# A change to a kernel

A Trainium2 kernel in raw Bass. Each change is traced through the code before it is run; then its result is given, and at the end why.

## The inputs

From the reference program:

~~~python
kernel_name = 'mk_conv_preact_d2_conv_nchw192_r2_4ca40f'
~~~

The reference program's inputs, by name, type and shape:

~~~text
x: float32 [4, 96, 128, 128]
L0_conv_ln_w: float32 [96]
L0_conv_ln_b: float32 [96]
L0_conv_q_w: float32 [96, 96]
L0_conv_q_dw: float32 [96, 1, 3, 3]
L0_conv_kv_w: float32 [48, 96]
L0_conv_kv_dw: float32 [48, 1, 3, 3]
L0_conv_proj_w: float32 [96, 96]
L0_conv_temperature: float32 [8, 1, 1]
L1_conv_w1: float32 [96, 96, 1, 1]
L1_conv_w3: float32 [96, 96, 3, 3]
L1_conv_w5: float32 [96, 96, 5, 5]
L1_conv_wd: float32 [96, 96, 3, 3]
L1_conv_wf: float32 [96, 384, 1, 1]
~~~

## The kernel

This version passes the check below. Parts that the changes do not touch are left out, as marked.

~~~python
from contextlib import ExitStack
import concourse.bass as bass
from concourse import mybir
def build_program(nc, x, ln_w, ln_b, q_w, q_dw, kv_w, kv_dw, proj_w, temperature, w1, w3, w5, wd, wf, out):
    f32, f16, bf16, i32 = mybir.dt.float32, mybir.dt.float16, mybir.dt.bfloat16, mybir.dt.int32
    ALU = mybir.AluOpType
    ACT = mybir.ActivationFunctionType
    AX = mybir.AxisListType
    B, C, H, W = x.shape
    P = 128
    HEADS, GROUPS = 8, 32
    CG = C // GROUPS
    KV = kv_w.shape[0]
    KC = KV // 2
    HD = C // HEADS
    CO = C + KV
    QK = C + KC
    EPS = 1e-5
    BANK = 512
    AR = BANK // W
    AT = H // AR
    AD = 4
    NP = CO + C
    DC = 6
    DK = CO // DC
    DM = 3 * DC
    BW = 129
    GR = 8
    GS = H // GR
    VP = 32
    LR = 8
    LS = H // LR
    XL = LR * W // BANK
    UG = 4
    TAPS = 25
    YSCALE = 32.0
    WTOP = 2048.0
    OR = 3
    BPU = 4
    UR = OR * BPU
    UNITS = -(-H // UR)
    LASTB = -(-(H - (UNITS - 1) * UR) // OR)
    LASTR = H - (UNITS - 1) * UR
    HC = W // 2
    PC = HC + 2
    RW = 2 * PC
    NPT = 5
    PLAIN = NPT * RW
    BLK = PLAIN + NPT * PC
    PART = 2 * (RW + PC)
    PARTS = ((0, 2 * RW, PART), (PART, PART + 3 * RW, BLK))
    plain_at = lambda p: (p - 3) * RW if p > 2 else PART + p * RW
    sum_at = lambda p: 2 * RW + (p - 3) * PC if p > 2 else PART + 3 * RW + p * PC
    YR = UR + 2
    SLOTS = 2 * (BPU + 1)
    KIND_TAPS = (2, 3, 3)
    KIND_AT = (0, 2, 5)
    PLANE_AT = (None, 0, PC)
    POINTS = (4, 3, 1, 0, 2)
    SECOND = {0: 5, 1: 6, 3: 7, 4: 8}
    NRT = 9
    NLOW = NPT + 2 * NRT
    BANKS = ((0, 2, 4, 6, 0), (2, 4, 0, 6, 2))
    KCOL = 256
    unit_blocks = lambda u: LASTB if u == UNITS - 1 else BPU
    ctx = ExitStack()
    with ctx:
        def sb(name, shape, dt=f32):
            return ctx.enter_context(nc.sbuf_tensor(name, shape, dt))
        START = 4
        counted = []
        def sem(name):
            counted.append(ctx.enter_context(nc.semaphore(name)))
            return counted[-1]
        def plain_sem(name):
            return ctx.enter_context(nc.semaphore(name))
        X = sb("X", [C, H * W])
        WORK = CO * H
        region = sb("region", [P, 26478])
        Q = region[:, 0:WORK].rearrange("p (c h) -> p c h", c=CO)
# ... lines 81 to 87 left out
        FOLDED_AT = (2 * 8 * NRT + NLOW) * C // 2 - 5 * 5 * C
        folded = W32[:, FOLDED_AT:].rearrange("p (y n) -> p y n", y=5)
        proj = sb("proj", [C, NP])
        V = sb("V", [P, 3, 3 * CO])
# ... lines 92 to 101 left out
        ps = ctx.enter_context(nc.psum_tensor("ps", [P, 8, BANK], f32))
# ... lines 103 to 111 left out
        T = work[:, 1940:1940 + 2 * DM * BW].rearrange("p (i m x) -> p i m x", i=2, m=DM)
        vT = work[:, 1940:1940 + AT * P]
        S = work[:, 0:2 * GR * QK].rearrange("p (i r c) -> p i r c", i=2, r=GR)
        vs = work[:, 6040:6040 + 2 * GR * VP].rearrange("p (i r c) -> p i r c", i=2, r=GR)
        Qf = region[:, 0:WORK]
        RING = SLOTS * BLK
        ring = lambda k: region[:, k * RING // 2:(k + 1) * RING // 2].bitcast(f16).rearrange("p (s e) -> p s e", e=BLK)
        hi, hi2, lo = (ring(k) for k in range(3))
        LOW_AT = 3 * RING // 2
        CSUM_AT = LOW_AT + BPU * BLK // 2
        PLN_AT = CSUM_AT + BPU * NPT * PC
        Y2_AT = PLN_AT + BPU * PLAIN
        ACC_AT = Y2_AT + YR * RW
        OB_AT = ACC_AT + 3 * UR * HC
# ... lines 126 to 130 left out
        YF = 5 * OR + 2
        assert LOWF_AT + 5 * BLK // 2 <= PLNF_AT and Y2F_AT + YF * RW <= OB_AT + UR * W
        def buffers(u):
            nb = 5 if u == 0 else unit_blocks(u)
            low_at, pln_at, y2_at, cs_at = (LOWF_AT, PLNF_AT, Y2F_AT, Y2F_AT) if u == 0 else (LOW_AT, PLN_AT, Y2_AT, CSUM_AT)
            low = region[0:C, low_at:low_at + nb * BLK // 2].bitcast(f16).rearrange("p (k e) -> p k e", e=BLK)
            pln = f32at(pln_at, nb * PLAIN).rearrange("p (k e) -> p k e", e=PLAIN)
            y2 = f32at(y2_at, (OR * nb + 2) * RW).rearrange("p (r e) -> p r e", e=RW)
            if u == 0:
                cs = [f32at(at, 5 * n * PC).rearrange("p (k e) -> p k e", k=5) for at, n in ((Y2F_AT + YF * RW, 2), (Y2F_AT, 3))]
            else:
                whole = f32at(cs_at, nb * NPT * PC).rearrange("p (k e) -> p k e", k=nb)
                cs = [whole[:, :, 3 * PC:], whole[:, :, 0:3 * PC], whole]
            return nb, low, pln, y2, cs
        def new_slots(u, i):
            return (0, 5) if u == 0 else (5 * i + 1, 5 * i + 1 + unit_blocks(u))
# ... lines 147 to 165 left out
        def col(i, n=C):
            return small[0:n, i:i + 1]
        LNW, LNB, TEMP, MEAN, VAR, MG, DEV, VG, RSTD, SA, SBI, AMAX, POW, WSC, OSC, DIAG, RN, NMX, DEN, RDEN, RES0 = range(21)
        GMAX, FMAX = 25, 26
        SUM, SQ, SHIFT, SPARE, MEAN2, NSH = 31, 32, 33, 34, 35, 36
        OSC_MHALF, OSC_MSIXTH, OSC_SIXTH, OSC_THIRD, OSC_THIRDS, OSC_HALF = range(37, 43)
        OSCS = ((OSC, 1.0), (OSC_MHALF, -0.5), (OSC_MSIXTH, -1.0 / 6), (OSC_SIXTH, 1.0 / 6), (OSC_THIRD, 1.0 / 3),
                (OSC_THIRDS, 2.0 / 3), (OSC_HALF, 0.5))
        def pair(name):
            return [sem(name + "0"), sem(name + "1")]
# ... lines 176 to 186 left out
        s_st = sem("image_vector_steps")
# ... lines 188 to 208 left out
        s_bn = sem("tile_statistics")
        s_xs = sem("x1_tile_sums")
        s_nl = [sem("next_rows_staged%d" % j) for j in range(3)]
        s_ns = sem("next_rows_summed")
        s_nsh = sem("next_shift")
        s_y2 = sem("normed_rows")
        s_zero = sem("zero_rows")
        s_pl = sem("row_planes")
        s_eta = sem("neighbour_differences")
        s_h = sem("high_parts")
        s_l = sem("low_parts")
        s_ext = pair("parts_placed")
        s_extlo = pair("low_parts_placed")
        s_dup = pair("shared_block_copied")
        s_firstp = pair("first_unit_placed")
        EXT, EXTLO, DUP, FIRSTP = 2 * 16, 8 * 16, 6 * 16, 7 * 16
        NPLACES = 14
        s_cv = sem("convolved_point")
        s_t1 = sem("first_point_copied")
        s_acc = sem("output_steps")
        s_res = sem("residual_added")
        s_out = sem("output_written")
        NPL, NH, NL, NCV, NACC = 8, 8, 4, 5, 9
        s_wt = plain_sem("weights_placed")
        NLOADS = 13
        N_RES, N_AMAX, N_GMAX, N_WSC = 7, 8, 10, 14
        N_COPIES = 4
        N_TURNED = 3 * (3 + 2)
        N_SPLIT = 12 + NRT * 6 + 1
        NPOOL = 17
        N_MEAN, N_VG, N_AFF = 1, 4, 7
        N_PRE, N_PPRE = 7, 2
        N_DIAG, N_SCALED, N_NMX, N_ATT, N_MBLK = 4, 6, 9, 11, 12
        SETS = AT // 4
        N_MEAN2 = N_MBLK + 3
        N_VG2, N_AFF2 = N_MEAN2 + 6, N_MEAN2 + 9
        N_MEANN = N_AFF2 + 3
        N_VGN, N_AFFN = N_MEANN + 6, N_MEANN + 9
        NST, NPST = N_AFFN, 6
        block = ctx.enter_context(nc.Block())
        class Steps:
            def __init__(self, s, base=0):
                self.s, self.base, self.n = s, base, 0
            def done(self, ins):
                ins.then_inc(self.s, 1)
                self.n += 1
            def value(self):
                return self.base + self.n
        @block.sync
        def _(sync):
# ... lines 259 to 281 left out
            def stage_rows(b, c, j, free):
                sync.wait_ge(s_ns, b * AT + free + START)
                sync.dma_start(stage[j], x[bass.ds((b + 1) % B, 1), :, c * AR:(c + 1) * AR, :]
                               .rearrange("o c h w -> (o c) (h w)")).then_inc(s_nl[j], 16)
            def place_weights():
                sync.wait_ge(s_split, N_SPLIT)
                places = [(wh[C:P], wh[0:32]), (wl[C:P], wh[32:64])]
                for q in range(2):
# ... lines 290 to 296 left out
                for dst, src in places:
                    sync.dma_start(dst, src).then_inc(s_wt, 16)
                assert len(places) == NPLACES
            def place_groups(signal, dst, low, at, m, k, part):
                x, z, end = PARTS[part]
                last = z - x
                sync.dma_start(dst[64:96, :, x:z - 2], low[64:96, :, x + 2:z]).then_inc(signal, 16)
                sync.dma_start(lo[64:96, at:at + m, z:end], low[64:96, k:k + m, z:end]).then_inc(signal, 16)
                sync.dma_start(lo[96:P, at:at + m, z:end - 1], low[64:96, k:k + m, z + 1:end]).then_inc(signal, 16)
            def place_first(b, part):
                low = buffers(0)[1]
                x, end = PARTS[part][0], PARTS[part][2]
                signal = s_firstp[part]
                sync.wait_ge(s_l, b * UNITS * NL + 2 * part + 2 + START)
                sync.dma_start(hi[C:P, 0:5, x:end], low[0:32, :, x:end]).then_inc(signal, 16)
                sync.dma_start(hi2[C:P, 0:5, x:end], low[32:64, :, x:end]).then_inc(signal, 16)
                sync.dma_start(lo[0:32, 0:5, x:end], low[64:96, :, x:end]).then_inc(signal, 16)
                sync.dma_start(lo[32:64, 0:5, x:end - 1], low[64:96, :, x + 1:end]).then_inc(signal, 16)
                place_groups(signal, lo[:, 0:5], low, 0, BPU, 1, part)
            def place_low(b, u):
                i = u % 2
                nb, low = buffers(u)[0:2]
                a, e = new_slots(u, i)
                flat = lambda t: t.rearrange("p s e -> p (s e)")
                sync.wait_ge(s_l, (b * UNITS + u + 1) * NL + START)
                sync.dma_start(flat(hi[C:P, a:e]), flat(low[0:32])).then_inc(s_ext[i], 16)
                sync.dma_start(flat(hi2[C:P, a:e]), flat(low[32:64])).then_inc(s_ext[i], 16)
                sync.dma_start(flat(lo[0:32, a:e]), flat(low[64:96])).then_inc(s_extlo[i], 16)
                sync.dma_start(flat(lo[32:64, a:e])[:, 0:nb * BLK - 1], flat(low[64:96])[:, 1:nb * BLK]).then_inc(s_extlo[i], 16)
                for part in range(2):
                    place_groups(s_extlo[i], lo[:, a:e], low, 5 * i, nb, 0, part)
            def write_out(b, u):
                r = LASTR if u == UNITS - 1 else UR
                rows = slice(u * UR, u * UR + r)
                sync.wait_ge(s_res, b * UNITS + u + 1 + START)
                sync.dma_start(out[bass.ds(b, 1), :, rows, :].rearrange("o c h w -> (o c) (h w)"), ob[:, 0:r * W]).then_inc(s_out, 16)
                with sync.If(b < B - 1):
                    sync.dma_start(X[:, u * UR * W:(u * UR + r) * W],
                                   x[bass.ds((b + 1) % B, 1), :, rows, :].rearrange("o c h w -> (o c) (h w)")) \
                        .then_inc(s_xlast if u == UNITS - 1 else s_x, 16)
            with sync.Fori(0, B) as b:
                sync.wait_ge(s_q, (b + 1) * AT + START)
                for c in range(AT):
                    stage_rows(b, c, c % 3, c - 2)
# ... lines 341 to 345 left out
                for u in range(UNITS):
                    if u + 2 < UNITS:
                        place_low(b, u + 2)
                    write_out(b, u)
            sync.wait_ge(s_out, B * UNITS * 16 + START)
        @block.gpsimd
        def _(pool):
            n = [0]
            def link(ins):
                n[0] += 1
                ins.then_inc(s_pool0, 1)
                pool.wait_ge(s_pool0, n[0])
# ... lines 358 to 402 left out
                def step(ins):
                    split.done(ins)
                    pool.wait_ge(s_split, split.value())
                pool.wait_ge(s_fold, N_COPIES + 5)
                h = [folded[:, y].rearrange("p (x c) -> p x c", x=5) for y in range(5)]
                def add(a, b_):
                    step(pool.tensor_tensor(wrow, a, b_, ALU.add))
                    return wrow
                def take(a, b_):
                    step(pool.tensor_tensor(wrow, a, b_, ALU.subtract))
                    return wrow
                def columns(rt, row):
                    pairs = row[:, 0:4].rearrange("p (k x) c -> p k x c", x=2)
                    odd, even = pairs[:, :, 1], pairs[:, :, 0]
                    step(pool.tensor_copy(fast[:, 0:2], odd))
                    step(pool.tensor_copy(fast[:, 2:8:5], row[:, 0:5:4]))
                    step(pool.tensor_tensor(fast[:, 3:5], row[:, 2:5:2], odd, ALU.subtract))
                    step(pool.tensor_tensor(fast[:, 5:7], even, odd, ALU.subtract))
                    step(pool.tensor_copy(wh[0:C, rt], fast))
                    step(pool.tensor_tensor(wl[0:C, rt], fast, wh[0:C, rt], ALU.subtract))
# ... lines 423 to 448 left out
                def residual(u, r):
                    pool.wait_ge(s_acc, (b * UNITS + u + 1) * NACC + START)
                    pool.tensor_tensor(ob[:, 0:r * W], ob[:, 0:r * W], X[:, bass.ds(u * UR * W, r * W)], ALU.add).then_inc(s_res, 1)
                def differences(u, whole):
                    n = b * UNITS + u
                    nb, _, pln, y2, _ = buffers(whole)
                    rows = y2.rearrange("p r e -> p (r e)")
                    at = lambda r: rows[:, r * RW:r * RW + nb * OR * RW].rearrange("p (k e) -> p k e", k=nb)[:, :, 0:2 * RW]
                    pool.wait_ge(s_h, n * NH + START)
                    pool.wait_ge(s_l, n * NL + START)
                    pool.wait_ge(s_y2, n + 1 + START)
                    pool.tensor_tensor(pln[:, :, 3 * RW:PLAIN], at(2), at(1), ALU.subtract).then_inc(s_eta, 1)
# ... lines 461 to 472 left out
        def _(pe):
# ... lines 474 to 509 left out
            def keep_warm(bank, count):
                for _ in range(count):
                    mm(ps[:, bank, 0:P], ident[:], ident[:], start=True, stop=True)
            def group_mean(st, moment, ready, at):
                pe.wait_ge(s_st, ready + START)
                st.done(mm(ps[0:C, 7, at:at + 1], gmean[:], col(moment), start=True, stop=True))
            NEXT_AT = 500
# ... lines 517 to 523 left out
            with pe.Fori(0, B) as b:
# ... lines 525 to 576 left out
                for j in range(2):
                    pe.wait_ge(s_vc[j], (b + 1) * (GS // 2) + START)
                pe.wait_ge(s_st, sv + N_MBLK + START)
                for k in range(SETS):
                    for j in range(AR):
                        if k >= 2:
                            pe.wait_ge(s_x1, (b * SETS + k - 2) * AR + j + 1 + START)
                        mm(ps[0:C, 4 * (k % 2) + j, :], mblk[VP * j:VP * (j + 1), :],
                           vT[VP * j:VP * (j + 1), k * BANK:(k + 1) * BANK], start=True, stop=True).then_inc(s_o, 1)
                pe.wait_ge(s_x1, (b * SETS + SETS - 1) * AR + START)
                keep_warm(0, 22)
# ... lines 588 to 591 left out
                def unit(u, i, k2, first, blocks, between):
                    n = b * UNITS + u
                    at = 5 * i
                    for g, p in enumerate(POINTS):
                        bank = BANKS[i][g]
                        if g == 0:
                            if first:
                                pe.wait_ge(s_wt, NPLACES * 16)
                                pe.wait_ge(s_h, n * NH + 4 + START)
                                pe.wait_ge(s_firstp[0], (b + 1) * FIRSTP + START)
                            else:
                                pe.wait_ge(s_dup[1 - i], (b * 5 + k2 + i) * DUP + START)
                                pe.wait_ge(s_h, (n + 1) * NH + START)
                                pe.wait_ge(s_ext[i], (b * 5 + k2 + i) * EXT + START)
                            pe.wait_ge(s_acc, (n - 1) * NACC + 5 + START)
                        elif g == 1 + i:
                            pe.wait_ge(s_acc, (n - 1) * NACC + 7 + START)
                        elif g == 4:
                            pe.wait_ge(s_t1, n + 1 + START)
                        if first and g == 2:
                            pe.wait_ge(s_h, n * NH + 8 + START)
                            pe.wait_ge(s_firstp[1], (b + 1) * FIRSTP + START)
                        for c, ck in enumerate((1, 2, 0)):
                            o = ps[0:C, bank:bank + 2, :].rearrange("p b n -> p (b n)")[:, ck * KCOL:ck * KCOL + blocks * HC]
                            def window(t, rows, second, x):
                                a = (sum_at(p) if ck == 0 else plain_at(p) + PLANE_AT[ck]) + x
                                return t[0:rows, at + second:at + second + blocks, a:a + HC]
                            rts = [(p, 0)] + ([(SECOND[p], 1)] if p in SECOND else [])
                            steps = []
# ... lines 621 to 625 left out
                            if ck == 0:
                                rows = 64 * len(rts)
                                steps.append((wp[0:rows, p, :], window(lo, rows, 0, 0)))
                            else:
                                for rt, second in rts:
                                    steps.append((wp[0:96, NPT + NRT * (ck - 1) + rt, :], window(lo, 96, second, 0)))
                            for k, (w, src) in enumerate(steps):
                                if g == 0 and c == 0 and k == n_high and not first:
                                    pe.wait_ge(s_extlo[i], (b * 5 + k2 + i) * EXTLO + START)
                                last = mm(o, w, src, start=k == 0, stop=k == len(steps) - 1)
                        last.then_inc(s_cv, 1)
                        if g in between:
                            between[g]()
                def next_mean():
                    pe.wait_ge(s_acc, (b * UNITS + UNITS - 2) * NACC + 7 + START)
                    group_mean(st, MEAN, sv + N_MEANN, NEXT_AT)
# ... lines 642 to 647 left out
                unit(UNITS - 1, 0, k2 + 1, False, LASTB,
                     {0: next_mean, 1: lambda: group_mean(st, VG, sv + N_VGN, NEXT_AT),
                      2: lambda: pe.wait_ge(s_sqrt, b * 3 + 4 + START)})
                assert st.n == NPST
        @block.scalar
        def _(act):
            act.wait_ge(s_pool0, NPOOL)
            act.wait_ge(s_pt, 7)
            act.wait_ge(s_dv, 1)
            act.activation(pT[:], ps[0:C, 0, CO:NP], ACT.Copy).then_inc(s_fold, 1)
            act.activation(proj[:, CO:NP], center, ACT.Copy).then_inc(s_fold, 1)
            act.wait_ge(s_pt, 9)
            act.activation(proj[:, 0:CO], ps[0:C, 2, 0:CO], ACT.Copy).then_inc(s_fold, 1)
            act.activation(cbias[:], ps[:, 3, 0:CO], ACT.Copy).then_inc(s_fold, 1)
            act.wait_ge(s_dv, N_WSC)
            for k in range(5):
                act.activation(folded[:, k], ps[0:C, (4 + k) % 8, 0:5 * C], ACT.Copy, scale=col(WSC)).then_inc(s_fold, 1)
            NEXT_AT = 500
            def deviation(products, at):
                act.wait_ge(s_pst, products + START)
                act.activation(col(RSTD), ps[0:C, 7, at:at + 1], ACT.Sqrt, bias=epsc[0:C]).then_inc(s_sqrt, 1)
            deviation(N_PPRE, 0)
            with act.Fori(0, B) as b:
# ... lines 671 to 673 left out
                def normed(t, i):
                    act.wait_ge(s_pa, b * AT + t + 1 - AD + START)
                    act.activation(y1[:, i, :], X[:, bass.ds(t * BANK, BANK)], ACT.Identity,
                                   bias=col(SBI), scale=col(SA)).then_inc(s_y1, 1)
                def squares(t, i):
                    act.wait_ge(s_pa, b * AT + t + 1 + START)
                    act.wait_ge(s_vr, b * AT + t - 1 + START)
                    act.activation(sq[:, i % 2], ps[:, 2 * i:2 * i + 2, :].rearrange("p b (r c) -> p (b r) c", r=2)[:, :, CO:NP],
                                   ACT.Square, scale=float(C) ** -0.5).then_inc(s_sq, 1)
                def deviations(t, i):
                    act.wait_ge(s_vr, b * AT + t + 1 + START)
                    act.activation(sd[:, i, :], vr[:, i, :], ACT.Sqrt, bias=epsc[:]).then_inc(s_sd, 1)
# ... lines 686 to 688 left out
                def quad(t4):
                    for i in range(AD):
                        squares(t4 * AD + i, i)
                        normed(t4 * AD + AD + i, i)
                        deviations(t4 * AD + i, i)
# ... lines 694 to 700 left out
                def evict(k2, i):
                    act.wait_ge(s_dw, b * DK + k2 * 2 + i + 1 + START)
                    act.activation(Q[:, bass.ds((k2 * 2 + i) * DC, DC), :].rearrange("p (k c) h -> p k (c h)", k=2),
                                   ps[:, 4 + 2 * i:6 + 2 * i, 0:3 * H], ACT.Copy).then_inc(s_qd, 1)
                def next_sums(c, j, loads, first=False):
                    act.wait_ge(s_nl[j], loads * 16 + START)
                    total = act.activation(ps[0:C, j, :], stage[j], ACT.Copy, accum_out=nsums[:, bass.ds(c, 1)])
                    if first:
                        total.then_inc(s_nsh, 1)
                        act.wait_ge(s_nsh, b * 2 + 1 + START)
                        act.activation(col(NSH), nsums[:, 0:1], ACT.Copy, scale=-1.0 / BANK).then_inc(s_nsh, 1)
                        act.wait_ge(s_nsh, b * 2 + 2 + START)
                    act.wait_ge(s_ns, b * AT + c + START)
                    act.activation(ps[0:C, 3, :], stage[j], ACT.Square, bias=col(NSH),
                                   accum_out=nsums[:, bass.ds(AT + c, 1)]).then_inc(s_ns, 1)
                def pair_of(k2, count, first=False):
                    evict(k2, 0)
                    for j in range(count):
                        if j == 1:
                            evict(k2, 1)
                        next_sums(k2 * 3 + j, j, b * (11 if j < 2 else 10) + k2 + 1, first and j == 0)
                    if count < 2:
                        evict(k2, 1)
# ... lines 724 to 730 left out
                with act.Fori(0, GS // 2) as g2:
                    n = b * (GS // 2) + g2
                    for i in range(2):
                        act.wait_ge(s_vt[i], n + START)
                        act.activation(vs[:, i, :, 0:KC], Q[:, QK:CO, bass.ds((g2 * 2 + i) * GR, GR)].rearrange("p c r -> p r c"),
                                       ACT.Copy).then_inc(s_vs[i], 1)
                    for i in range(2):
                        act.wait_ge(s_vt[i], n + 1 + START)
                        act.activation(vT[:, bass.ds((g2 * 2 + i) * 2 * P, 2 * P)], ps[:, 1 + i, 0:2 * P], ACT.Copy).then_inc(s_vc[i], 1)
                act.wait_ge(s_st, sv + N_DIAG + START)
                act.activation(col(DIAG, QK), col(DIAG, QK), ACT.Sqrt).then_inc(s_sqrt, 1)
                act.wait_ge(s_st, sv + N_NMX + START)
                act.activation(att[0:C, 2 * P + 32:2 * P + 32 + KC], att[0:C, 2 * P:2 * P + KC], ACT.Exp, bias=col(NMX),
                               accum_out=col(DEN)).then_inc(s_exp, 1)
# ... lines 745 to 747 left out
                        act.wait_ge(s_xs, (b * SETS + k) * 2 + u - 1 + START)
                        act.activation(junk[u], X[:, bass.ds((k * 2 + u) * 2 * BANK, 2 * BANK)], ACT.Square,
                                       bias=col(MEAN), scale=-1.0,
                                       accum_out=tsums[:, bass.ds(AT + k * 2 + u, 1)]).then_inc(s_xs, 1)
                act.activation(col(SPARE), epsc[0:C], ACT.Sqrt)
                deviation(N_PPRE + b * NPST + 4, 0)
                def rows_normed(u, whole):
                    y2 = buffers(whole)[3]
                    first, r = (0, UR + OR) if whole == 0 else (u * UR + 1, YR if whole < UNITS - 1 else LASTR - 1)
                    src = X[:, 0:r * W] if whole == 0 else X[:, bass.ds(first * W, r * W)]
                    y2 = y2[:, 2:2 + r] if whole == 0 else y2[:, 0:r]
                    act.activation(y2.rearrange("p r (c j) -> p r c j", c=2)[:, :, :, 1:1 + HC],
                                   src.rearrange("p (r j c) -> p r c j", j=HC, c=2),
                                   ACT.Identity, bias=col(SBI), scale=col(SA)).then_inc(s_y2, 1)
                def highs(u, i, whole):
                    n = b * UNITS + u
                    nb, _, pln, _, cs = buffers(whole)
                    a, e = new_slots(whole, i)
                    def plain(dst, part):
                        x, z, end = PARTS[part]
                        src = pln[:, :, 3 * RW:PLAIN] if part == 0 else pln[:, :, 0:3 * RW]
                        act.activation(dst[0:C, a:e, x:z], src, ACT.Copy).then_inc(s_h, 1)
                    def sums(dst, part):
                        x, z, end = PARTS[part]
                        src = cs[part]
                        act.activation(dst[0:C, a:e, z:end], src, ACT.Copy).then_inc(s_h, 1)
                    if whole == 0:
                        for part in range(2):
                            act.wait_ge(s_pl, n * NPL + (3, 7)[part] + START)
                            plain(hi, part)
                            act.wait_ge(s_pl, n * NPL + (4, 8)[part] + START)
                            sums(hi, part)
                            plain(hi2, part)
                            sums(hi2, part)
                    else:
                        act.wait_ge(s_pl, n * NPL + 6 + START)
                        plain(hi, 1)
                        plain(hi, 0)
                        act.wait_ge(s_pl, n * NPL + 8 + START)
                        for dst in (hi, hi2):
                            if dst is hi2:
                                plain(hi2, 1)
                                plain(hi2, 0)
                            sums(dst, 0)
                            sums(dst, 1)
                def copy_shared(u, i, k2, first):
                    n = b * UNITS + u
                    at, to = 5 * i + BPU, 5 * (1 - i)
                    if first:
                        for part in range(2):
                            act.wait_ge(s_firstp[part], (b + 1) * FIRSTP + START)
                    else:
                        act.wait_ge(s_ext[i], (b * 5 + k2 + i) * EXT + START)
                        act.wait_ge(s_extlo[i], (b * 5 + k2 + i) * EXTLO + START)
                    act.wait_ge(s_cv, n * NCV + START)
                    for t, rows, x, end in ((hi, slice(0, P), 0, BLK), (hi2, slice(0, P), 0, BLK),
                                            (lo, slice(0, 64), 0, PART - 1), (lo, slice(0, 64), PART, BLK - 1),
                                            (lo, slice(64, 96), 0, 2 * RW - 2), (lo, slice(64, 96), PART, PART + 3 * RW - 2)):
                        act.dma_start(t[rows, to, x:end], t[rows, at, x:end]).then_inc(s_dup[i], 16)
                def first_point(u, i, blocks):
                    n = b * UNITS + u
                    bank = BANKS[i][0]
                    act.wait_ge(s_cv, n * NCV + 1 + START)
                    act.wait_ge(s_acc, n * NACC + START)
                    act.activation(acc[:, 1, :, 0:blocks * HC],
                                   ps[0:C, bank:bank + 2, :].rearrange("p b n -> p (b n)")[:, 0:3 * KCOL]
                                   .rearrange("p (c n) -> p c n", c=3)[:, :, 0:blocks * HC],
                                   ACT.Copy, scale=col(OSC_MHALF)).then_inc(s_t1, 1)
                def window(m, i, k2, whole):
                    n = b * UNITS + m
                    if whole > 1:
                        act.wait_ge(s_pl, n * NPL + 6 + START)
                    rows_normed(m + 1, whole)
                    act.wait_ge(s_cv, n * NCV + START)
                    if whole > 1:
                        act.wait_ge(s_dup[1 - i], (b * 5 + k2 + i) * DUP + START)
                    highs(m + 1, 1 - i, whole)
                    copy_shared(m, i, k2, whole == 1)
                    first_point(m, i, BPU)
                act.wait_ge(s_st, sv + N_AFF2 + START)
                rows_normed(0, 0)
                highs(0, 0, 0)
                window(0, 0, 0, 1)
                with act.Fori(0, (UNITS - 3) // 2) as k2:
                    window(k2 * 2 + 1, 1, k2, 2)
                    window(k2 * 2 + 2, 0, k2 + 1, 2)
                window(UNITS - 2, 1, (UNITS - 3) // 2, UNITS - 1)
                first_point(UNITS - 1, 0, LASTB)
                deviation(N_PPRE + b * NPST + 6, NEXT_AT)
        @block.vector
        def _(dve):
            v = nc.vector
            setup = Steps(s_dv)
            def link(steps, ins):
                steps.done(ins)
                dve.wait_ge(steps.s, steps.value())
            dve.wait_ge(s_w, NLOADS * 16)
            dve.wait_ge(s_pool0, NPOOL)
# ... lines 846 to 853 left out
            def statistics(m):
                for k in range(XL):
                    v.bn_stats(stats[:, bass.ds(m * XL + k, 1), :].rearrange("p o s -> p (o s)"),
                               X[:, bass.ds((m * XL + k) * BANK, BANK)]).then_inc(s_bn, 1)
            def first_statistics(k):
                dve.wait_ge(s_first[k], UG * 16)
                with dve.Fori(k * UG, (k + 1) * UG) as m:
                    statistics(m)
# ... lines 862 to 883 left out
            NEXT_AT = 500
            def spread_of(st, pst, mean, spread, at):
                dve.wait_ge(s_pst, pst + 1 + START)
                link(st, v.tensor_copy(col(MG), ps[0:C, 7, at:at + 1]))
                link(st, v.tensor_tensor(col(DEV), col(mean), col(MG), ALU.subtract))
                link(st, v.scalar_tensor_tensor(col(VG), col(DEV), col(DEV), col(VAR), ALU.mult, spread))
            def affine(st, root, scale):
                dve.wait_ge(s_sqrt, root + START)
                link(st, v.reciprocal(col(RSTD), col(RSTD)))
                link(st, v.tensor_scalar(col(SA), col(RSTD), scale, None, ALU.mult))
                st.done(v.scalar_tensor_tensor(col(SBI), col(MG), -1.0, col(SA), ALU.mult, ALU.mult))
            def moments(st, source, mean, shift):
                link(st, v.tensor_reduce(col(SUM), source[:, 0:AT], AX.X, ALU.add))
                link(st, v.tensor_scalar(col(SHIFT), col(SUM), -1.0 / (H * W) if shift == MEAN else 1.0 / (H * W), col(shift),
                                         ALU.mult, ALU.add))
                link(st, v.tensor_scalar(col(mean), col(SUM), 1.0 / (H * W), None, ALU.mult))
            def squares_of(st, source):
                link(st, v.tensor_reduce(col(SQ), source[:, AT:], AX.X, ALU.add))
                link(st, v.tensor_scalar(col(VAR), col(SQ), 1.0 / (H * W), None, ALU.mult))
                link(st, v.scalar_tensor_tensor(col(VAR), col(SHIFT), col(SHIFT), col(VAR), ALU.mult, ALU.subtract))
# ... lines 904 to 910 left out
            with dve.Fori(0, B) as b:
# ... lines 912 to 914 left out
                def variances(t, i):
                    dve.wait_ge(s_sq, b * AT + t + 1 + START)
                    v.tensor_reduce(vr[:, i, :], sq[:, i % 2], AX.X, ALU.add).then_inc(s_vr, 1)
                def scaled(t, i):
                    n = b * AT + t
                    dve.wait_ge(s_sd, n + 1 + START)
                    v.reciprocal(rr[:, i, :], sd[:, i, :]).then_inc(s_rr, 1)
                    dve.wait_ge(s_rr, n + 1 + START)
                    dve.wait_ge(s_q, n - 1 + START)
                    v.tensor_tensor(pq[:, i % 2], ps[:, 2 * i:2 * i + 2, :].rearrange("p b (r c) -> p (b r) c", r=2)[:, :, 0:CO],
                                    rr[:, i, :].unsqueeze(2).broadcast_to([P, AR, CO]), ALU.mult).then_inc(s_pq, 1)
# ... lines 926 to 998 left out
                def planes(u, whole):
                    n = b * UNITS + u
                    nb, _, pln, y2, cs = buffers(whole)
                    rows = y2.rearrange("p r e -> p (r e)")
                    slot = lambda k: pln[:, :, k * RW:(k + 1) * RW]
                    at = lambda r, count: rows[:, r * RW:r * RW + nb * OR * RW].rearrange("p (k e) -> p k e", k=nb)[:, :, 0:count * RW]
                    done = lambda k: dve.wait_ge(s_pl, n * NPL + k + START)
                    dve.wait_ge(s_l, n * NL + START)
                    dve.wait_ge(s_y2, n + 1 + START)
                    if whole > 1:
                        dve.wait_ge(s_eta, b * (UNITS - 2) + u - 1 + START)
                    flat = pln.rearrange("p k e -> p (k e)").rearrange("p (q e) -> p q e", e=RW)
                    def wide(steps=1):
                        v.tensor_tensor(pln[:, :, 0:3 * RW], at(2, 3), at(0, 3), ALU.subtract).then_inc(s_pl, steps)
                    def narrow():
                        v.tensor_tensor(pln[:, :, 3 * RW:PLAIN], at(2, 2), at(1, 2), ALU.subtract).then_inc(s_pl, 1)
                    def point_0_and_inf():
                        v.scalar_tensor_tensor(slot(0), slot(0), -2.0, slot(1), ALU.mult, ALU.add).then_inc(s_pl, 1)
                        v.scalar_tensor_tensor(slot(2), slot(1), -2.0, slot(2), ALU.mult, ALU.add).then_inc(s_pl, 1)
                    def points_1():
                        v.scalar_tensor_tensor(slot(3), slot(3), -2.0, slot(4), ALU.mult, ALU.add).then_inc(s_pl, 1)
                        v.scalar_tensor_tensor(slot(4), at(1, 1), -2.0, slot(4), ALU.mult, ALU.add).then_inc(s_pl, 1)
                    def column_sums(part):
                        p0, p1 = ((3, 5), (0, 3))[part]
                        pairs = pln[:, :, p0 * RW:p1 * RW].rearrange("p k (q e) -> p k q e", e=RW)
                        v.tensor_tensor(cs[part].rearrange("p k (q j) -> p k q j", j=PC),
                                        pairs[:, :, :, PC:RW], pairs[:, :, :, 1:1 + PC], ALU.add).then_inc(s_pl, 1)
                    if whole == 0:
                        narrow()
                        done(1)
                        points_1()
                        done(3)
                        dve.wait_ge(s_split, N_SPLIT)
                        column_sums(0)
                        lows(u, 0, 0, 0, 0)
                        wide()
                        done(5)
                        point_0_and_inf()
                        done(7)
                        column_sums(1)
                        lows(u, 0, 0, 0, 1)
                    else:
                        if whole == 1:
                            narrow()
                        wide(1 if whole == 1 else 2)
                        if whole == 1:
                            done(1)
                        points_1()
                        done(2)
                        point_0_and_inf()
                        done(6)
                        if whole == 1:
                            for part in range(2):
                                dve.wait_ge(s_firstp[part], (b + 1) * FIRSTP + START)
                        v.tensor_tensor(cs[2].rearrange("p k (q j) -> p (k q) j", j=PC), flat[:, :, PC:RW], flat[:, :, 1:1 + PC],
                                        ALU.add).then_inc(s_pl, 2)
                def lows(u, i, k2, whole, part=None):
                    n = b * UNITS + u
                    nb, low, pln, _, cs = buffers(whole)
                    a, e = new_slots(whole, i)
                    if whole > 1:
                        dve.wait_ge(s_ext[1 - i], (b * 5 + k2) * EXT + START)
                        dve.wait_ge(s_extlo[1 - i], (b * 5 + k2) * EXTLO + START)
                    def low_of(x, end, src):
                        v.tensor_tensor(low[:, :, x:end], src, hi[0:C, a:e, x:end], ALU.subtract).then_inc(s_l, 1)
                    def plain(part, high):
                        x, z, end = PARTS[part]
                        dve.wait_ge(s_h, n * NH + high + START)
                        low_of(x, z, pln[:, :, 3 * RW:PLAIN] if part == 0 else pln[:, :, 0:3 * RW])
                    def sums(part, high):
                        x, z, end = PARTS[part]
                        dve.wait_ge(s_h, n * NH + high + START)
                        low_of(z, end, cs[part])
                    if whole == 0:
                        plain(part, 4 * part + 1)
                        dve.wait_ge(s_pl, n * NPL + 4 * part + 4 + START)
                        sums(part, 4 * part + 2)
                    else:
                        plain(1, 1)
                        plain(0, 2)
                        dve.wait_ge(s_pl, (n + 1) * NPL + START)
                        sums(0, 3)
                        sums(1, 4)
                def product(i, g, blocks):
                    bank = BANKS[i][g]
                    return ps[0:C, bank:bank + 2, :].rearrange("p b n -> p (b n)")[:, 0:3 * KCOL] \
                        .rearrange("p (c n) -> p c n", c=3)[:, :, 0:blocks * HC]
                def first_rows(u, i, blocks):
                    n = b * UNITS + u
                    row = lambda r: acc[:, r, :, 0:blocks * HC]
                    step = lambda dst, g, factor, src: v.scalar_tensor_tensor(
                        row(dst), product(i, g, blocks), col(factor), row(src), ALU.mult, ALU.add).then_inc(s_acc, 1)
                    dve.wait_ge(s_t1, n + 1 + START)
                    dve.wait_ge(s_cv, n * NCV + 2 + START)
                    step(2, 1, OSC_MSIXTH, 1)
                    step(1, 1, OSC_SIXTH, 1)
                    dve.wait_ge(s_cv, n * NCV + 3 + START)
                    dve.wait_ge(s_acc, n * NACC + 1 + START)
                    step(0, 2, OSC_SIXTH, 2)
                    dve.wait_ge(s_acc, n * NACC + 2 + START)
                    step(1, 2, OSC_THIRD, 1)
                    step(2, 2, OSC_THIRDS, 2)
                def last_rows(u, i, blocks):
                    n = b * UNITS + u
                    row = lambda r: acc[:, r, :, 0:blocks * HC]
                    step = lambda dst, g, factor: v.scalar_tensor_tensor(
                        row(dst), product(i, g, blocks), col(factor), row(dst), ALU.mult, ALU.add).then_inc(s_acc, 1)
                    dve.wait_ge(s_cv, n * NCV + 4 + START)
                    dve.wait_ge(s_acc, n * NACC + 5 + START)
                    step(0, 3, OSC_HALF)
                    dve.wait_ge(s_cv, n * NCV + 5 + START)
                    step(2, 4, OSC)
                def outputs(u, blocks):
                    n = b * UNITS + u
                    grid = ob.rearrange("p (k i j c) -> p c i k j", i=OR, j=HC, c=2)[:, :, :, 0:blocks]
                    kind = lambda c: acc[:, :, c, 0:blocks * HC].rearrange("p i (k j) -> p i k j", j=HC)
                    dve.wait_ge(s_acc, n * NACC + 7 + START)
                    dve.wait_ge(s_out, n * 16 + START)
                    for c in range(2):
                        v.tensor_tensor(grid[:, c], kind(1 + c), kind(0), ALU.add).then_inc(s_acc, 1)
                def window(m, i, k2, whole):
                    planes(m + 1, whole)
                    last_rows(m - 1, 1 - i, BPU)
                    lows(m + 1, 1 - i, k2 + i, whole)
                    outputs(m - 1, BPU)
                    first_rows(m, i, BPU)
                planes(0, 0)
                planes(1, 1)
                lows(1, 1, 0, 1)
                first_rows(0, 0, BPU)
                with dve.Fori(0, (UNITS - 3) // 2) as k2:
                    window(k2 * 2 + 1, 1, k2, 2)
                    window(k2 * 2 + 2, 0, k2 + 1, 2)
# ... lines 1132 to 1144 left out
_INS = ['x', 'L0_conv_ln_w', 'L0_conv_ln_b', 'L0_conv_q_w', 'L0_conv_q_dw', 'L0_conv_kv_w', 'L0_conv_kv_dw',
        'L0_conv_proj_w', 'L0_conv_temperature', 'L1_conv_w1', 'L1_conv_w3', 'L1_conv_w5', 'L1_conv_wd', 'L1_conv_wf']
def kernel(**inputs):
# ... lines 1148 to 1153 left out
    for name in _INS:
        a = _np.ascontiguousarray(inputs[name])
        arrays[f"in_{name}_dram"] = a
        args.append(nc.dram_tensor(f"in_{name}_dram", a.shape, _mybir.dt.from_np(a.dtype), kind="ExternalInput").ap())
    shape = inputs['x'].shape
    args.append(nc.dram_tensor("out_0_dram", shape, _mybir.dt.float32, kind="ExternalOutput").ap())
# ... lines 1160 to 1163 left out
~~~

## The check

Each version is built for the chip and then run in the instruction-level simulator with its race detector on. The run must end, and the outputs must be finite and agree with the reference within bounds. A version can fail by a data race, a semaphore race, a deadlock, NaN or inf, wrong values, a read of memory that it has not written, or a refusal by the build. The simulator fills memory that was never written with NaN and refuses most reads of bytes that still belong to an earlier tile. The race detector takes semaphore waits and drains, with what follows from them, as order. Queue order serves between TensorE's matmuls and transposes, except in the row-tile case below; on another engine it does not order a compute instruction's write after an earlier compute instruction's read, whatever the distance. It also counts as data races, when nothing orders them, two engines on one PSUM bank and 32-partition quadrant, reads included; two matmuls from different row tiles of one tiling mode into one bank and quadrant; and two Pool instructions in which different Q7 cores both read or both write the same 16 partitions, the cores being counted from each operand's start partition. A wait on an engine's compute instruction covers its earlier compute instructions. Most reads of SBUF or PSUM bytes last written under another tensor's name are refused, padding included.

## Change 1, to the kernel above

~~~diff
--- before.py
+++ after.py
@@ -212,6 +212,7 @@
         s_ns = sem("next_rows_summed")
         s_nsh = sem("next_shift")
         s_y2 = sem("normed_rows")
+        s_y2v = sem("first_rows_normed_by_vector")
         s_zero = sem("zero_rows")
         s_pl = sem("row_planes")
         s_eta = sem("neighbour_differences")
@@ -221,7 +222,8 @@
         s_extlo = pair("low_parts_placed")
         s_dup = pair("shared_block_copied")
         s_firstp = pair("first_unit_placed")
-        EXT, EXTLO, DUP, FIRSTP = 2 * 16, 8 * 16, 6 * 16, 7 * 16
+        s_firstlo = pair("first_unit_low_parts_placed")
+        EXT, EXTLO, DUP, FIRSTP, FIRSTLO = 2 * 16, 8 * 16, 6 * 16, 2 * 16, 5 * 16
         NPLACES = 14
         s_cv = sem("convolved_point")
         s_t1 = sem("first_point_copied")
@@ -310,9 +312,9 @@
                 sync.wait_ge(s_l, b * UNITS * NL + 2 * part + 2 + START)
                 sync.dma_start(hi[C:P, 0:5, x:end], low[0:32, :, x:end]).then_inc(signal, 16)
                 sync.dma_start(hi2[C:P, 0:5, x:end], low[32:64, :, x:end]).then_inc(signal, 16)
-                sync.dma_start(lo[0:32, 0:5, x:end], low[64:96, :, x:end]).then_inc(signal, 16)
-                sync.dma_start(lo[32:64, 0:5, x:end - 1], low[64:96, :, x + 1:end]).then_inc(signal, 16)
-                place_groups(signal, lo[:, 0:5], low, 0, BPU, 1, part)
+                sync.dma_start(lo[0:32, 0:5, x:end], low[64:96, :, x:end]).then_inc(s_firstlo[part], 16)
+                sync.dma_start(lo[32:64, 0:5, x:end - 1], low[64:96, :, x + 1:end]).then_inc(s_firstlo[part], 16)
+                place_groups(s_firstlo[part], lo[:, 0:5], low, 0, BPU, 1, part)
             def place_low(b, u):
                 i = u % 2
                 nb, low = buffers(u)[0:2]
@@ -611,6 +613,7 @@
                         if first and g == 2:
                             pe.wait_ge(s_h, n * NH + 8 + START)
                             pe.wait_ge(s_firstp[1], (b + 1) * FIRSTP + START)
+                        late = []
                         for c, ck in enumerate((1, 2, 0)):
                             o = ps[0:C, bank:bank + 2, :].rearrange("p b n -> p (b n)")[:, ck * KCOL:ck * KCOL + blocks * HC]
                             def window(t, rows, second, x):
@@ -630,9 +633,16 @@
                                 for rt, second in rts:
                                     steps.append((wp[0:96, NPT + NRT * (ck - 1) + rt, :], window(lo, 96, second, 0)))
                             for k, (w, src) in enumerate(steps):
-                                if g == 0 and c == 0 and k == n_high and not first:
+                                if first and g in (0, 2) and k >= n_high:
+                                    late.append((o, w, src))
+                                    continue
+                                if g == 0 and c == 0 and k == n_high:
                                     pe.wait_ge(s_extlo[i], (b * 5 + k2 + i) * EXTLO + START)
-                                last = mm(o, w, src, start=k == 0, stop=k == len(steps) - 1)
+                                last = mm(o, w, src, start=k == 0, stop=k == len(steps) - 1, skip_group_check=first)
+                        if first and g in (0, 2):
+                            pe.wait_ge(s_firstlo[g // 2], (b + 1) * FIRSTLO + START)
+                            for o, w, src in late:
+                                last = mm(o, w, src, start=False, stop=True, skip_group_check=True)
                         last.then_inc(s_cv, 1)
                         if g in between:
                             between[g]()
@@ -751,18 +761,24 @@
                                        accum_out=tsums[:, bass.ds(AT + k * 2 + u, 1)]).then_inc(s_xs, 1)
                 act.activation(col(SPARE), epsc[0:C], ACT.Sqrt)
                 deviation(N_PPRE + b * NPST + 4, 0)
+                FIRST_ACT = 9
                 def rows_normed(u, whole):
                     y2 = buffers(whole)[3]
-                    first, r = (0, UR + OR) if whole == 0 else (u * UR + 1, YR if whole < UNITS - 1 else LASTR - 1)
+                    first, r = (0, FIRST_ACT) if whole == 0 else (u * UR + 1, YR if whole < UNITS - 1 else LASTR - 1)
                     src = X[:, 0:r * W] if whole == 0 else X[:, bass.ds(first * W, r * W)]
                     y2 = y2[:, 2:2 + r] if whole == 0 else y2[:, 0:r]
                     act.activation(y2.rearrange("p r (c j) -> p r c j", c=2)[:, :, :, 1:1 + HC],
                                    src.rearrange("p (r j c) -> p r c j", j=HC, c=2),
                                    ACT.Identity, bias=col(SBI), scale=col(SA)).then_inc(s_y2, 1)
-                def highs(u, i, whole):
+                def highs(u, i, whole, midway=None):
                     n = b * UNITS + u
                     nb, _, pln, _, cs = buffers(whole)
                     a, e = new_slots(whole, i)
+                    def copied(part):
+                        x, z, end = PARTS[part]
+                        act.wait_ge(s_h, n * NH + 4 * part + 2 + START)
+                        act.activation(hi2[0:C, a:e, x:z], hi[0:C, a:e, x:z], ACT.Copy).then_inc(s_h, 1)
+                        act.activation(hi2[0:C, a:e, z:end], hi[0:C, a:e, z:end], ACT.Copy).then_inc(s_h, 1)
                     def plain(dst, part):
                         x, z, end = PARTS[part]
                         src = pln[:, :, 3 * RW:PLAIN] if part == 0 else pln[:, :, 0:3 * RW]
@@ -777,8 +793,9 @@
                             plain(hi, part)
                             act.wait_ge(s_pl, n * NPL + (4, 8)[part] + START)
                             sums(hi, part)
-                            plain(hi2, part)
-                            sums(hi2, part)
+                            if part:
+                                midway()
+                            copied(part)
                     else:
                         act.wait_ge(s_pl, n * NPL + 6 + START)
                         plain(hi, 1)
@@ -786,6 +803,8 @@
                         act.wait_ge(s_pl, n * NPL + 8 + START)
                         for dst in (hi, hi2):
                             if dst is hi2:
+                                if midway:
+                                    midway()
                                 plain(hi2, 1)
                                 plain(hi2, 0)
                             sums(dst, 0)
@@ -796,6 +815,7 @@
                     if first:
                         for part in range(2):
                             act.wait_ge(s_firstp[part], (b + 1) * FIRSTP + START)
+                            act.wait_ge(s_firstlo[part], (b + 1) * FIRSTLO + START)
                     else:
                         act.wait_ge(s_ext[i], (b * 5 + k2 + i) * EXT + START)
                         act.wait_ge(s_extlo[i], (b * 5 + k2 + i) * EXTLO + START)
@@ -817,16 +837,21 @@
                     n = b * UNITS + m
                     if whole > 1:
                         act.wait_ge(s_pl, n * NPL + 6 + START)
-                    rows_normed(m + 1, whole)
+                    if whole > 1:
+                        rows_normed(m + 1, whole)
                     act.wait_ge(s_cv, n * NCV + START)
                     if whole > 1:
                         act.wait_ge(s_dup[1 - i], (b * 5 + k2 + i) * DUP + START)
-                    highs(m + 1, 1 - i, whole)
+                    if whole == 1:
+                        highs(m + 1, 1 - i, whole, lambda: first_point(m, i, BPU))
+                    else:
+                        highs(m + 1, 1 - i, whole)
                     copy_shared(m, i, k2, whole == 1)
-                    first_point(m, i, BPU)
+                    if whole > 1:
+                        first_point(m, i, BPU)
                 act.wait_ge(s_st, sv + N_AFF2 + START)
                 rows_normed(0, 0)
-                highs(0, 0, 0)
+                highs(0, 0, 0, lambda: rows_normed(1, 1))
                 window(0, 0, 0, 1)
                 with act.Fori(0, (UNITS - 3) // 2) as k2:
                     window(k2 * 2 + 1, 1, k2, 2)
@@ -1005,6 +1030,10 @@
                     done = lambda k: dve.wait_ge(s_pl, n * NPL + k + START)
                     dve.wait_ge(s_l, n * NL + START)
                     dve.wait_ge(s_y2, n + 1 + START)
+                    if whole == 0:
+                        dve.wait_ge(s_y2v, b + 1 + START)
+                    if whole == 1:
+                        dve.wait_ge(s_h, (n - 1) * NH + 6 + START)
                     if whole > 1:
                         dve.wait_ge(s_eta, b * (UNITS - 2) + u - 1 + START)
                     flat = pln.rearrange("p k e -> p (k e)").rearrange("p (q e) -> p q e", e=RW)
@@ -1050,6 +1079,7 @@
                         if whole == 1:
                             for part in range(2):
                                 dve.wait_ge(s_firstp[part], (b + 1) * FIRSTP + START)
+                                dve.wait_ge(s_firstlo[part], (b + 1) * FIRSTLO + START)
                         v.tensor_tensor(cs[2].rearrange("p k (q j) -> p (k q) j", j=PC), flat[:, :, PC:RW], flat[:, :, 1:1 + PC],
                                         ALU.add).then_inc(s_pl, 2)
                 def lows(u, i, k2, whole, part=None):
@@ -1122,6 +1152,11 @@
                     lows(m + 1, 1 - i, k2 + i, whole)
                     outputs(m - 1, BPU)
                     first_rows(m, i, BPU)
+                FIRST_ACT = 9
+                dve.wait_ge(s_st, sv + N_AFF2 + START)
+                v.tensor_scalar(yf[:, 2 + FIRST_ACT:].rearrange("p r (c j) -> p r c j", c=2)[:, :, :, 1:1 + HC],
+                                X[:, FIRST_ACT * W:(UR + OR) * W].rearrange("p (r j c) -> p r c j", j=HC, c=2),
+                                col(SA), col(SBI), ALU.mult, ALU.add).then_inc(s_y2v, 1)
                 planes(0, 0)
                 planes(1, 1)
                 lows(1, 1, 0, 1)
~~~

### Trace

1. Hunks in diff order.
- New counted semaphores `s_y2v` and `s_firstlo[0..1]`; FIRSTP goes from 7*16 to 2*16, and FIRSTLO is 5*16.
- `place_first`: the `hi`/`hi2` DMAs stay on `s_firstp[part]`; the `lo` DMAs and `place_groups` move to `s_firstlo[part]`.
- PE `unit`: for `first` and g in (0, 2), low-part matmuls are collected in `late` and issued after all three ck groups with `start=False`.
- ACT: `rows_normed` for unit 0 shrinks from 15 rows to 9; `copied` makes `hi2` from `hi`; `midway` moves `rows_normed(1, 1)` and `first_point(0)` earlier; `copy_shared` gains waits.
- DVE: `planes` gains waits on `s_y2v`, `s_h` and `s_firstlo`; a `tensor_scalar` writes `yf` rows 11 and up.

2. Constants: C=96, W=H=128, AR=4, UR=12, UNITS=11, HC=64, PC=66, RW=132, KCOL=256, BANK=512. `(UNITS - 3) // 2` is 4.

3. Do the DMA counts match? On `s_firstp[part]` there are two DMAs, 32 per image. On `s_firstlo[part]` there are two `lo` DMAs plus three in `place_groups`, 80 per image. Waits are `(b + 1) * FIRSTP + START` and `(b + 1) * FIRSTLO + START`, which are full totals: for b=0, 36 and 84. Both new names are made through `sem`, so they join `counted` like their neighbours. No partial count can meet them.

4. Can the next image's `place_first` increment while a waiter still waits on the old total? It follows `s_l` of image b+1. DVE reaches that after its own `s_firstp` and `s_firstlo` waits in `planes(1, 1)`. PE and ACT waits precede the products and copies that later units need. Closed.

5. DVE share of unit 0 rows. ACT writes y2 rows 2..10 from X rows 0..8. DVE writes from row 11 with X rows 9..14, which is six rows; 2 + 15 = 17 = YF. The view's definition is left out, but YF is 17. SA and SBI come from the `affine` step ending in `st.done`, and the new `dve.wait_ge(s_st, sv + N_AFF2 + START)` covers it. Fp32 SBUF operands with [P,1] scalars are legal on this engine. The reader waits for both `s_y2 >= n+1+START` and `s_y2v >= b+1+START`. Neither row range overlaps the other.

6. `copied`: for part 0 it waits `s_h >= n*8 + 2 + START`, after `hi` plain and sums; for part 1 the value is 6. It reads `hi[0:C, 0:5]` that those wrote and increments to 4 and 8. PE's waits for 4 and 8 remain right. `hi[C:P]` by DMA is other partitions.

7. Does moving `rows_normed(1, 1)` before `copied(1)` open a hazard? It writes at Y2_AT = 20790, up to 22638. ACT has by then waited `s_pl` 8 of unit 0, so DVE has finished with y2F. DVE's remaining reads in `lows(0, ..., 1)` are of pln, cs[1] and `hi` of the first unit; they were equally unordered against `rows_normed(1, 1)` before, which gives no closure by itself, and the exact LOWF, PLNF and Y2F addresses are left out. The assert ending at OB_AT + 1536 = 26478 allows Y2F at 24234 or below; disjointness is not settled by printed lines.

8. `planes(1, 1)` overwrites pln. ACT's last read of the first pln and cs is `sums(hi, 1)`, the sixth `s_h`; the new wait `s_h >= (n-1)*8 + 6 + START` covers it. `hi2` no longer reads pln.

9. `first_point(0)` in `midway` writes acc row 1, possibly over first-unit buffers. Before it ACT waits `s_pl` 8 of unit 1. That increment comes from DVE after `s_l`, `s_h` 6, `s_firstp` and `s_firstlo` waits. First-unit lows, ACT reads and DMAs are therefore finished.

10. Deadlock question: `first_point` waits `s_cv` 1 of unit 0. PE g=0 needs `s_h` 4, `s_firstp[0]` and `s_firstlo[0]`, all from unit 0's part 0. None depends on ACT's `hi2` for unit 1. No cycle is found.

11. PE, first unit, g=0: p=4, bank=BANKS[0][0]=0, blocks=4. Output columns in flattened banks 0..1 are `ck*256 : ck*256 + 256`. Hence ck=1 is bank 0 columns 256..511, ck=2 is bank 1 columns 0..255, and ck=0 is bank 0 columns 0..255. The loop order is (1, 2, 0). The high steps' source list is partly left out, but they are the steps with k < n_high.

12. Does splitting the groups keep their accumulation? Before, ck=1 ran high and low completely, then ck=0 opened bank 0; clearing bits then did no harm to finished sums. Now the order is: ck=1 highs (k=0 with `start=True`), ck=2 highs, ck=0 highs with `start=k == 0` true, then the lates with `start=False`.

13. The Trainium skill's PSUM page says a `first_mm` matmul clears the written bits over the whole 2 KiB bank on the quadrants written, data untouched. All outputs are `ps[0:C]`, quadrants 0..2. So ck=0's first high matmul in bank 0 clears the bits of columns 256..511, where ck=1's high sum is waiting.

14. The first late item is ck=1's: `mm(o, w, src, start=False, stop=True, skip_group_check=True)`. Its columns have clear bits, so it overwrites. Further ck=1 lates add onto that. The high product is lost and only low parts remain. ck=2 is alone in bank 1 and survives; ck=0 is the last opener of bank 0 and survives.

15. The same occurs at g=2: p=1, bank 4, with ck=1 in columns 256..511 and ck=0 opening bank 4 afterwards. g=1, 3 and 4 are not deferred and keep whole groups. `skip_group_check` does not change the bits. The `mm` helper is left out, so whether it forwards the argument is unseen.

16. Consequence: in unit 0 of each image, kind 1 of points 4 and 1 lacks its main term. `first_point` copies it scaled into acc, `first_rows` adds g=2, and `outputs` writes kind 1 + kind 0 to one column parity of rows 0..11. The numbers are finite, since the lows are finite, but far from the convolution.

17. Does the deferral cause a race? All PE matmuls share the queue, and `s_cv` is on the last late; readers wait for it. g=1 reads `lo` after the g=0 wait on `s_firstlo[0]`, and g=3, 4 after `s_firstlo[1]`. Order is sound; only the accumulation is not.

18. Weighing: the lost partial sum is certain on every schedule, while step 7's unseen addresses and the `mm` signature are only possible faults. The forecast is finite wrong values in the first twelve rows of each image.

Verdict before the run: it gives wrong values (chance of passing: 7 in 100).

### Result

The version failed with a data race.

~~~text
RaceCondition: Single-core race (core 0)
READ(region) without proper synchronization with prior op WRITE(region) which is Activation instruction #256, but this READ is only synchronized with Activation instructions through #255. The current op is SDMA packets on HWDGE queue of Activation (qActDynamicHW) engines 0,1,2,3,4,5,6,7,8,9,10,11,12,13,14,15 (#1 on engine 0).
Prior Instruction I-3582 : ACT Activation wait:S[high_parts]>=R[Activation_tmp_3579] out=[dt.float16@region_set+10296:[[52956, 96], [990, 5], [1, 396]]] in=[dt.float16@region_set+396:[[52956, 96], [990, 5], [1, 396]], 0, 1, 0] func=ActivationFunctionType.Copy  update:S[high_parts]++1
Current Instruction I-3630 : ACT DMACopy out=[dt.float16@region_set+14850:[[52956, 128], [1, 990]]] in=[dt.float16@region_set+13860:[[52956, 128], [1, 990]]] queue=qActDynamicHW mode=Copy oob_is_err=True cce_op=AluOpType.bypass single_packet=False ant_dge_precooked=False  update:S[shared_block_copied0]+=16
~~~

## Trying a fix

The unordered write is Activation #256: offset 10296 is ring `hi2` (9900) plus PART (396), the first `Copy` of `copied(1)`. The DMA I-3630 reads slot 4 at 13860 and writes slot 5 at 14850, in `copy_shared(0, ...)`. Before the change, `rows_normed(1, 1)` followed every unit 0 `hi2` write, so its `s_y2`, passed on by DVE through `s_pl`, covered them. The change runs it in `midway`, before `copied(1)`, and neither placement semaphore covers `hi2[0:C]`. The DMA needs the eighth `s_h` of unit 0; a wait in the `first` branch serves, and later images share it. Separately, steps 12 to 15 hold: ck=0's start clears ck=1's bits in the shared bank. It must open without a start there, on bits ck=1's start already cleared.

~~~diff
--- before.py
+++ after.py
@@ -639,5 +639,6 @@
                                 if g == 0 and c == 0 and k == n_high:
                                     pe.wait_ge(s_extlo[i], (b * 5 + k2 + i) * EXTLO + START)
-                                last = mm(o, w, src, start=k == 0, stop=k == len(steps) - 1, skip_group_check=first)
+                                opens = k == 0 and not (first and g in (0, 2) and ck == 0)
+                                last = mm(o, w, src, start=opens, stop=k == len(steps) - 1, skip_group_check=first)
                         if first and g in (0, 2):
                             pe.wait_ge(s_firstlo[g // 2], (b + 1) * FIRSTLO + START)
@@ -817,4 +818,5 @@
                             act.wait_ge(s_firstp[part], (b + 1) * FIRSTP + START)
                             act.wait_ge(s_firstlo[part], (b + 1) * FIRSTLO + START)
+                        act.wait_ge(s_h, (n + 1) * NH + START)
                     else:
                         act.wait_ge(s_ext[i], (b * 5 + k2 + i) * EXT + START)
~~~

The wait covers both `copied(1)` writes. Its increments precede it in the ACT queue and need nothing from `copy_shared`, so no cycle arises; unit 1's `s_h` increments come after the counted ones. At g=0 and g=2, ck=0 now overwrites on clear bits and leaves ck=1's bits set, so every late product adds. No count changes. The remaining risk is another order lost by the early `rows_normed(1, 1)`, or an overlap at the unprinted addresses. Chance of passing: 77 in 100.

The patched version passed the check.

The run bears out that the added `s_h` wait orders the shared-block copies after unit 0's `hi2` writes, and it cures the race. The counted activations stand in the ACT queue before unit 1's `highs`, though the two of `copied(1)` after its moved `rows_normed(1, 1)`, so nothing that the change moved is undone. The placement semaphores do cover the part 0 writes of `hi2[0:C]`, through `s_h` 6; they miss only the two of `copied(1)`. The start-flag hunk was run only together with it, so its need is not proven alone. It also rests on lines left out, the `mm` helper and the list of high steps. The patched version was not run on a chip.

## Why change 1 failed

What decides the case is that a DMA issued from the ACT queue does not await the completion of earlier activations; the message shows this. Until the change, the early row write's place behind the `hi2` writes gave the order. DVE's new wait reaches only `s_h` count 6, and the `s_cv` count that `first_point` awaits needs only 4.

The second fault, which no run showed apart, would follow from the PSUM page's rule: a start clears the written bits of the whole bank in the quadrants written, so a later product without a start overwrites there.

On a chip nothing explicit orders the first pair either, but ten activations after the reported write precede the DMA in an eight-deep queue, so actual harm is unclear (not run).

The trace in hindsight. Step 7 examined the move of `rows_normed(1, 1)` only for its destination addresses. It never asked what its `s_y2` increment had covered while it stood after the `hi2` writes. Step 6 closed `copied` on PE's waits and "other partitions", and no step traced the DMAs in `copy_shared`, of which those for `hi` and `hi2` read all 128 partitions of slot 4. Listing its waits (`s_firstp`, `s_firstlo`, `s_cv`) and those ACT passes between `copied(1)` and it (`s_cv` in `window`, `s_pl` of unit 1, `s_cv` and `s_acc` in `first_point`), and following each back would have shown none reaching `s_h` 7 or 8. Step 9's `s_h` 6 says nothing of the later writes of `copied(1)`, and step 17 checked order mainly for PE.

Steps 12 to 15 rest soundly on the PSUM page. That second fault is likely real, but no run got past the race with it in place; the patched version lacks it, since ck=0 there opens without a start. A race that would be met first should have been sought before wrong values were ranked as the likely failure.

To carry over. When a signalled instruction is moved ahead of others on its engine, list every access its increment used to cover, and re-derive the order for each later access that relied on it, on any engine or by a DMA, those from that engine's own queue included.
